# A change to a kernel

A Trainium2 kernel in raw Bass. Each change is traced through the code before it is run; then its result is given, and at the end why.

## The inputs

From the reference program:

~~~python
kernel_name = 'mk_vit_tower_postln_d1_tok_img256_r4_62a9c7'
~~~

The reference program's inputs, by name, type and shape:

~~~text
x: float32 [4, 3, 224, 224]
L0_tok_ln1_g: float32 [192]
L0_tok_ln1_b: float32 [192]
L0_tok_W1: float32 [192, 64]
L0_tok_b1: float32 [64]
L0_tok_ln2_g: float32 [64]
L0_tok_ln2_b: float32 [64]
L0_tok_Wp1: float32 [64, 64]
L0_tok_bp1: float32 [64]
L0_tok_lnp_g: float32 [64]
L0_tok_lnp_b: float32 [64]
L0_tok_Wp2: float32 [64, 64]
L0_tok_bp2: float32 [64]
L0_ffn_gate_w: float32 [64, 8]
L0_ffn_gate_b: float32 [8]
L0_ffn_w1: float32 [8, 64, 256]
L0_ffn_b1: float32 [8, 256]
L0_ffn_w2: float32 [8, 256, 64]
L0_ffn_b2: float32 [8, 64]
~~~

## The kernel

This version passes the check below. Parts that the changes do not touch are left out, as marked.

~~~python
from contextlib import ExitStack
import numpy as np
import concourse.bass as bass
from concourse import mybir
F32 = mybir.dt.float32
F16 = mybir.dt.float16
U32 = mybir.dt.uint32
I32 = mybir.dt.int32
ACT = mybir.ActivationFunctionType
ALU = mybir.AluOpType
AX = mybir.AxisListType
B, CH, IMG, PATCH = 4, 3, 224, 8
HP = IMG // PATCH
ROWS = B * HP
W = HP
D = 64
D2 = 2 * D
PD = CH * PATCH * PATCH
HALF = PD // 2
GW = 4
NB = W // GW
BLK = GW * ROWS
T = ROWS * W
COPIES = 3
E = 8
F = 256
FC = F // 128
CAP = -(-5 * COPIES * T // (4 * E))
KT_FULL = W - GW
KT_REST = T - KT_FULL * 128
KT = KT_FULL + 1
SHARE = 128 - ROWS
NPAIR = KT_FULL // 2 + 1
LAST = NPAIR - 1
ROUND_BLOCKS = [range(0, 4)]
DENSE = range(4, NB)
NR = len(ROUND_BLOCKS)
PARTS = [slice(r.start * GW, r.stop * GW) for r in ROUND_BLOCKS]
ENDS = [PARTS[0]] + [slice(j * GW, (j + 1) * GW) for j in DENSE]
FINAL = [1, 0, 2, 3]
DROPPED = [slice(ENDS[1].start, ENDS[2].stop), ENDS[0], ENDS[3]]
RTOK = [len(r) * BLK for r in ROUND_BLOCKS]
RTILES = [(n + E * 127) // 128 for n in RTOK]
RTILE0 = [sum(RTILES[:r]) for r in range(NR)]
NTILE = sum(RTILES)
STRIDE = [-(-n // 128) * 128 for n in RTOK]
RECORD = 66
FILL = 21
FILLS = [-(-(E * STRIDE[r] + 128 * RTILES[r]) // (128 * FILL)) for r in range(NR)]
SROWS = [n * 128 * FILL for n in FILLS]
NOWHERE = 1 << 20
PAIRS = NB * NPAIR
# ... lines 53 to 60 stand in the diff
    pairs = []
    for r in range(NR):
        end = RTILE0[r] + RTILES[r]
        for t in range(RTILE0[r], end, 2):
            pairs.append(range(t, min(t + 2, end)))
    return pairs
TP = tile_pairs()
TURNED = NPAIR - FIRST_TURN
CHUNKS = E * FC
MASK = 2.0 ** 120
SHIFT = LAST_BLOCK - 1
IN_TABLE = "the table's own arithmetic keeps every entry inside its tensor"
EPS = 1e-5
NORM_EPS = 1e-12
BIG = 3.4028234663852886e38
INF_AS = 10000.0
SPLIT = 256.0
WTOP = 8192.0
KEYS = [slice(0, 64), slice(64, 128)]
G8 = [slice(w, min(w + 2 * GW, W)) for w in range(0, W, 2 * GW)]
NG = len(G8)
HALVES = [slice(0, 4 * GW), slice(4 * GW, W)]
TURN = NB * GW + 5
F_BANK = [("S", 0), ("S", 1), ("S", 2), ("S", 3), ("R", 1), ("R", 3), ("R", 0)]
def layout():
    at, n = {}, 0
    for name, width in (("w1p", CH * D2), ("g1", CH), ("bl1", CH), ("b1", 1), ("wp1", D), ("g2", 1), ("bl2", ROWS),
                        ("bp1", D), ("centre", D2), ("ident", 128), ("pair", 2), ("mean", 128), ("diag", W),
                        ("gp", 1), ("bp", 1), ("wp2", D2), ("bp2", D), ("stack", D), ("base", ROWS), ("image", ROWS),
                        ("ramp", E), ("gate_b", E), ("gate_w", E), ("eb1", E * FC), ("ids", PARTS[0].stop), ("offset", NR * E), ("reset", E * GW),
                        ("tiles", max(RTILES)), ("strict", ROWS)):
        at[name] = slice(n, n + width)
        n += width
    return at, n
AT, PACKED = layout()
EARLY = AT["diag"].stop
def pack(v):
    c = np.zeros((128, PACKED), np.float32)
    def put(name, a):
        c[:a.shape[0], AT[name]] = a.reshape(a.shape[0], -1)
    put("ident", np.eye(128))
    put("stack", np.tile(np.eye(D), (2, 1)))
    b, hp = np.divmod(np.arange(ROWS), HP)
    put("base", COPIES * (b[:, None] < b[None, :]) + (b[:, None] == b[None, :]) * (hp[:, None] < hp[None, :]))
    put("image", b[:, None] == b[None, :])
    put("ramp", np.tile(E - np.arange(E), (128, 1)))
    halves = np.kron(np.eye(2), np.ones((D, D)))
    put("centre", np.eye(D2) - halves / D)
    put("pair", halves[:, [0, D]])
    def twice(a):
        return np.concatenate([a, a])
    def patch_rows(a):
        two = np.zeros((2, PATCH * PATCH, CH, 2, a.shape[-1]), np.float32)
        for i in range(2):
            two[i, :, :, i] = a.reshape(PATCH * PATCH, CH, -1)
        return two.reshape(128, CH, 2, -1)
    put("w1p", patch_rows(v["L0_tok_W1"]))
    for name, key in (("g1", "tok_ln1_g"), ("bl1", "tok_ln1_b")):
        put(name, twice(v["L0_" + key].reshape(PATCH * PATCH, CH)))
    which = np.arange(128) // (PATCH * PATCH)
    put("diag", np.concatenate([np.eye(TURN - 1, W), np.ones((1, W))]))
    put("mean", (which[:, None] == which[None, :]) / PD)
    for name, key in (("b1", "tok_b1"), ("g2", "tok_ln2_g"), ("gp", "tok_lnp_g"), ("bp", "tok_lnp_b"), ("wp1", "tok_Wp1")):
        put(name, twice(v["L0_" + key].reshape(D, -1)))
    wp2 = np.zeros((2, D, 2, D), np.float32)
    wp2[0, :, 0] = wp2[1, :, 1] = v["L0_tok_Wp2"]
    put("wp2", wp2.reshape(D2, D2))
    put("bl2", np.tile(v["L0_tok_ln2_b"][:, None], (1, ROWS)))
    for name, key in (("bp1", "tok_bp1"), ("bp2", "tok_bp2"), ("gate_b", "ffn_gate_b")):
        put(name, np.tile(v["L0_" + key], (128, 1)))
    put("gate_w", v["L0_ffn_gate_w"])
    put("eb1", v["L0_ffn_b1"].reshape(E * FC, 128).T)
    r = np.arange(ROWS)[:, None]
    put("ids", np.concatenate([r * (q.stop - q.start) + np.arange(q.stop - q.start) for q in PARTS], 1))
    put("offset", np.tile(np.concatenate([np.arange(E) * n - 1 for n in STRIDE]), (ROWS, 1)))
    put("reset", np.tile(np.arange(GW) > 0, (ROWS, E)))
    put("tiles", np.arange(max(RTILES))[None])
    put("strict", r < r.T)
    return c
def add(n, k):
    return n + k if k else n
def vit_layer(nc, packed, x, w1, w2, b2, out, records, results):
    with ExitStack() as ctx:
# ... lines 144 to 265 left out
        pS = ctx.enter_context(nc.psum_tensor("pS", [128, 4, 512], F32))
# ... lines 267 to 269 left out
        def scores_at(g):
            return pair_banks[g % 3 if g < NEAR else (g - NEAR) % 2]
        def turned_at(n):
            return (pR[:, 2] if n < TURNED else pS[:, 2])[:, 0:128].bitcast(F16)
        def tile_hidden_at(n):
            return pR[:, 1] if n < TURNED - 1 else pS[:, 0]
        def outputs_at(n):
            return pR[:, 2, 128:128 + 2 * D] if n < TURNED - 2 else (pR[:, 1] if n % 2 else pS[:, 1])[:, 0:2 * D]
# ... lines 278 to 343 left out
        s_exp = sem("s_exp")
        s_es = sem("s_es")
# ... lines 346 to 368 left out
        ld_x = [sem(f"ld_x{n}") for n in range(len(TP))]
# ... lines 370 to 415 left out
        def _(sp):
# ... lines 417 to 436 left out
            for n, tiles in enumerate(TP):
# ... lines 438 to 460 left out
        def _(pool):
# ... lines 462 to 546 left out
            def scatter_results(t):
                r = tile_round(t)
                pool.wait_ge(s_ys, next(n for n, tiles in enumerate(TP) if t in tiles) + 1)
# ... lines 550 to 554 left out
            for j in range(last):
# ... lines 556 to 560 left out
                if j == LAST_BLOCK - 2:
                    pool.wait_ge(s_exp, NPAIR * j)
# ... lines 563 to 570 left out
        def _(act):
# ... lines 572 to 633 left out
            def take_values(j):
                act.wait_ge(s_av, NPAIR * (j + 1))
# ... lines 636 to 638 left out
            def exponentials(j):
                for p in range(NPAIR):
                    g = j * NPAIR + p
# ... lines 642 to 645 left out
                    if j == LAST_BLOCK and p >= FIRST_TURN + 2:
                        relus(p - FIRST_TURN - 2)
# ... lines 648 to 656 left out
                    if j > 1 and p == (0 if j == LAST_BLOCK else 2):
# ... lines 658 to 660 left out
                    if j and j < LAST_BLOCK and p == 9:
                        h2_rows(j - 1)
                    if j and p == (LAST - 1 if j == LAST_BLOCK else LAST):
                        copy_columns(j - 1)
                    if j == LAST_BLOCK and p >= FIRST_TURN:
                        take_columns(p - FIRST_TURN)
                        if p == 9:
                            h2_rows(j - 1)
                    if j == LAST_BLOCK and p == 5:
                        take_x16(0)
                    if j == LAST_BLOCK and p == 6:
                        take_hot(0)
            def h2_rows(j):
                act.wait_ge(s_proot, 2 * j + 2)
                for w in range(GW):
                    nc.scalar.activation(h2_all[:, j * GW + w], pt[:, 2, w], ACT.Copy,
                                         scale=ps_small[:, 5, w:w + 1]).then_inc(s_h2, 1)
                act.wait_ge(s_h2, GW * (j + 1))
                blk = slice(j * GW, (j + 1) * GW)
                nc.scalar.activation(halves[:, blk, 0:D], h2_all[:, blk], ACT.Copy, scale=SPLIT).then_inc(s_hi, 1)
            def dropped_rows(j):
                act.wait_ge(s_drop, 3 * j + 3)
                for w in range(GW):
                    nc.scalar.activation(od_all[:, j * GW + w], h2_all[:, j * GW + w], ACT.Copy,
                                         scale=od_small[:, 2, w:w + 1]).then_inc(s_od, 1)
            def copy_columns(j):
                act.wait_ge(s_h2t, j + 1)
                nc.scalar.copy(xcol[:], pM[0:D, 0:BLK]).then_inc(s_xh, 1)
            def gate_exp(j):
                act.wait_ge(s_lm, j + 1)
                nc.scalar.activation(lg[:, 3], lg[:, 2], ACT.Exp).then_inc(s_pe, 1)
            def keep_dropped(n, c):
                q = DROPPED[n]
                act.wait_ge(s_od, q.stop)
                nc.scalar.copy(o_all[:, c, q], od_all[:, q]).then_inc(s_oc, 1)
            def take_columns(n):
                act.wait_ge(s_T, n + 1)
                if n < TURNED and n >= 2:
                    act.wait_ge(s_Y, n - 1)
                if n >= 3:
                    act.wait_ge(s_H, n - 2)
                k = 128 * len(TP[n])
                nc.scalar.copy(xh[:, n % 3, 0:k], turned_at(n)[:, 0:k]).then_inc(s_xt, 1)
            def relus(n):
                tiles = TP[n]
                if tiles[0] == RTILE0[tile_round(tiles[0])]:
                    act.wait_ge(s_tab, tile_round(tiles[0]) + 1)
                _, of = nc.values_load_multi_w_load_instructions(
                    tab_e[0:1, tiles.start:tiles.stop], engines=(mybir.EngineType.Activation,), min_val=0, max_val=E - 1,
                    skip_runtime_bounds_check_because=IN_TABLE)
                act.wait_ge(s_H, n + 1)
                if n >= 3:
                    act.wait_ge(s_Y, n - 2)
                for q, e in enumerate(of):
                    for k in range(FC):
                        o = tile_hidden_at(n)[:, (q * FC + k) * 128:(q * FC + k + 1) * 128]
                        nc.scalar.activation(hm[:, n % 3, q, k], o, ACT.Relu,
                                             bias=eb1s[:].rearrange("p (e k) -> p e k", k=FC)[:, bass.ds(e, 1), k]
                                             ).then_inc(s_relu, 1)
            def take_x16(b):
                act.wait_ge(s_x16, b + 1)
                if b == 2:
                    act.wait_ge(s_dense, CHUNKS // 4)
                nc.scalar.copy(xhl[:, b % 2], pM[:, 0:BLK // 2].bitcast(F16)).then_inc(s_xhl, 1)
            def take_hot(b):
                act.wait_ge(s_turn, b + 1)
                if b == 0:
                    act.wait_ge(s_clear, 1)
                nc.scalar.copy(hot_t[0:E, b % 2], pHot).then_inc(s_hott, 1)
                nc.scalar.activation(hot_s[:, b % 2], pHot, ACT.Copy, scale=wmax[0:E, 7:8]).then_inc(s_hott, 1)
            def keep_chunk(n):
                act.wait_ge(s_chunk, n + 1)
                if n < 2 * NE:
                    act.wait_ge(s_es, PAIRS)
                else:
                    act.wait_ge(s_dense, (n - 2 * NE) // (2 * FC) + 1)
                c = n % CHUNKS
                nc.scalar.activation(chunk_kept(n), chunk_at(n), ACT.Relu,
                                     bias=eb1s[:, c:c + 1]).then_inc(s_kept, 1)
            def keep_expert(i):
                for k in range(FC):
                    keep_chunk(i * FC + k)
            def take_dense(b):
                act.wait_ge(s_dense, CHUNKS // 4 * (b + 1))
                if b == 2:
                    act.wait_ge(s_yb, 1)
                nc.scalar.copy(yacc[:, b % 2], dense_at(b)).then_inc(s_yacc, 1)
            for j in range(NB):
                exponentials(j)
            last = NB - 1
            take_values(last)
# ... lines 752 to 764 stand in the diff
                    dropped_rows(last - 1)
                    take_x16(1)
# ... lines 767 to 773 stand in the diff
                if e == 0:
                    take_dense(0)
                if e == 1:
                    copy_columns(last)
                if e == 2:
                    keep_dropped(0, 0)
                    keep_dropped(0, 1)
                if e == 3:
                    keep_dropped(0, 2)
                if e == 4:
                    gate_exp(last)
                if e == 5:
                    keep_dropped(1, 0)
                if e == 6:
                    take_x16(2)
                if e == 7:
                    take_hot(2)
            for e in range(E):
                keep_expert(2 * E + e)
                if e == 0:
                    take_dense(1)
                if e in (1, 2):
                    keep_dropped(1, e)
                if e == 3:
                    dropped_rows(last)
                if e == 5:
                    for c in range(COPIES):
                        keep_dropped(2, c)
            take_dense(2)
            for i, n in enumerate(FINAL):
                for c in range(COPIES):
                    act.wait_ge(s_out, i * COPIES + c + 1)
                    for b in (2, 3):
                        store(act, n, c, b)
        @block.tensor
        def _(pe):
            MM = pe.matmul
            pe.wait_ge(ld_pack, 16)
            for c in range(CH):
                MM(pR[:, 1, 0:1], w1p[:, c], packed_at("bl1")[:, c:c + 1], start=(c == 0), stop=(c == CH - 1))
            MM(pR[0:ROWS, 2, 0:D], packed_at("bl2", D), packed_at("wp1", D),
               start=True, stop=True).then_inc(s_bias, 1)
            pe.wait_ge(s_gained, 1)
            for c in range(CH):
                i = MM(pR[:, 0, 0:D2], packed_at("mean"), w1g[:, c], start=(c == 0), stop=(c == CH - 1))
            i.then_inc(s_mean, 1)
            pe.wait_ge(s_b1, 1)
            MM(pR[:, 1, 1:2], packed_at("centre"), b1c[:, 0:1], start=True, stop=True).then_inc(s_b1c, 1)
            def pairs_of(g):
                return range((G8[g].stop - G8[g].start) // 2)
            def turn_patches(c, g):
                if c:
                    pe.wait_ge(s_trc, (c - 1) * NG + g + 1)
                pe.wait_ge(s_oa if g < 2 else s_op, 2 * c + g % 2 + 1)
                for q in pairs_of(g):
                    w = G8[g].start + 2 * q
                    i = pe.transpose(pS[:, g, q * ROWS:(q + 1) * ROWS],
                                     ordered[c][:, w:w + 2].rearrange("p w d -> p (w d)"), ident[0:ROWS, 0:ROWS])
                i.then_inc(s_tr, 1)
            def project(c, g):
                pe.wait_ge(s_trc, c * NG + g + 1)
                n = len(pairs_of(g)) * ROWS
                MM(pR[:, g, 0:n], w1c[:, c], xt[:, g, 0:n], start=(c == 0), stop=(c == CH - 1)).then_inc(s_mm, 1)
            def second_product(g):
                pe.wait_ge(s_trc, (CH - 1) * NG + g + 1)
                pe.wait_ge(s_u, 2 * (g + 1))
                for q in pairs_of(g):
                    w = G8[g].start + 2 * q
                    u = ucols[:, w // 2 * ROWS:(w // 2 + 1) * ROWS]
                    MM(pS[0:ROWS, g, q * D2:(q + 1) * D2], u, wp1d[:].rearrange("p h d -> p (h d)"),
                       start=True, stop=True)
                    MM(pDot[:, w:w + 2], u, pairb[:], start=True, stop=True)
                for q in pairs_of(g):
                    w = G8[g].start + 2 * q
                    i = MM(pSum[:, w:w + 2], usq[:, g % 2, q * ROWS:(q + 1) * ROWS], packed_at("pair"),
                           start=True, stop=True)
                i.then_inc(s_ssq, 1)
            def outer_bias(g):
                n = (G8[g].stop - G8[g].start) * D
                MM(pR[0:ROWS, g, 0:n], r2t[:], outer[:, G8[g]].rearrange("p w d -> p (w d)"),
# ... lines 854 to 910 left out
            def scores(g):
                j, p = divmod(g, NPAIR)
                if g >= 3:
                    pe.wait_ge(s_exp, g - 2 if g < NEAR + 2 else g - 1)
# ... lines 915 to 930 left out
            def values(g):
                j, p = divmod(g, NPAIR)
# ... lines 933 to 990 left out
            def pair_experts(n):
                tiles = TP[n]
# ... lines 993 to 998 left out
            def turn_pair(n):
                pe.wait_ge(ld_x[n], 16 * len(TP[n]))
                if n < TURNED:
                    if n:
                        pe.wait_ge(s_xt, n)
                    if n >= 3:
                        pe.wait_ge(s_yv, TP[n - 3].stop)
                elif n > TURNED:
                    pe.wait_ge(s_xt, n)
                for q, t in enumerate(TP[n]):
                    i = pe.transpose(turned_at(n)[:, q * 128:(q + 1) * 128], x16[:, t, 0:128], ident16[:])
                i.then_inc(s_T, 1)
            def hidden_pair(n, of):
                pe.wait_ge(s_xt, n + 1)
                if n:
                    pe.wait_ge(s_relu, FC * TP[n - 1].stop)
# ... lines 1015 to 1022 left out
            def outputs_pair(n, of):
                pe.wait_ge(s_relu, FC * TP[n].stop)
                back = n - 1 if n < TURNED - 2 else n - 2
                if back >= 0:
                    pe.wait_ge(s_yv, TP[back].stop)
# ... lines 1028 to 1059 left out
            def dense_chunk(n):
# ... lines 1061 to 1064 left out
                if n == 1:
                    pe.wait_ge(s_yv, TP[TURNED - 3].stop)
                    pe.wait_ge(s_xt, TURNED)
                elif n == CHUNKS + 2:
                    pe.wait_ge(s_relu, FC * NTILE)
                elif n == CHUNKS + 3:
                    pe.wait_ge(s_xt, len(TP))
# ... lines 1072 to 1080 left out
                               start=False, stop=(w1_of is ew1l))
                i.then_inc(s_chunk, 1)
            def dense_expert(i):
                for k in range(FC):
                    dense_chunk(i * FC + k)
            def dense_outputs(b, m):
                o = dense_at(b)
                if m == 0:
                    if b == 0:
                        pe.wait_ge(s_att, NB)
                        pe.wait_ge(ld_b2e, 16 * E)
                    elif b == 1:
                        pe.wait_ge(s_yv, NTILE)
                    else:
                        pe.wait_ge(s_yacc, 1)
                    for k in range(PIECES):
                        MM(o[0:D], b2e[:, k], hot_s[:, b % 2], start=(k == 0), stop=False)
                first = b * CHUNKS + m * 2 * FC
                pe.wait_ge(s_kept, first + 2 * FC)
                for k in range(FC):
                    for h, r in enumerate(KEYS):
                        i = MM(o[r], ew2[:, FC * (2 * m + h) + k], chunk_kept(first + FC * h + k),
                               start=(m == 0 and k == 0 and h == 1), stop=(m == E // 2 - 1 and k == FC - 1))
                i.then_inc(s_dense, 1)
            def rows_back(b):
                pe.wait_ge(s_yacc, b + 1)
                if b == 0:
                    pe.wait_ge(s_yv, NTILE)
                elif b == 1:
                    pe.wait_ge(s_y, 1)
                else:
                    pe.wait_ge(s_hott, 2 * len(DENSE))
                for w in range(GW):
                    i = MM(pBack[b][:, w], yacc[:, b % 2, w * ROWS:(w + 1) * ROWS], packed_at("stack"), start=True, stop=True)
                i.then_inc(s_yb, 1)
            pe.wait_ge(ld_rest, 16)
            pe.wait_ge(zeroed, 6)
            last = NB - 1
            scores(0)
            scores(1)
            experts = {}
            for g in range(PAIRS):
                j, p = divmod(g, NPAIR)
                n = p - FIRST_TURN if j == last else -1
                if n == 0:
                    pe.wait_ge(ld_w2, 16)
                    pe.wait_ge(ld_b2p, 16 * PIECES)
                    pe.wait_ge(s_wscale, 1)
                    pe.wait_ge(s_whigh, 4)
                    pe.wait_ge(s_wlow, 4)
                    pe.wait_ge(s_id16, 1)
                if n >= 0:
                    turn_pair(n)
                if n >= 2:
                    outputs_pair(n - 2, experts.pop(n - 2))
                if g + 2 < NEAR + 2:
                    scores(g + 2)
                elif NEAR < g < PAIRS - 1:
                    scores(g + 1)
                if n >= 0:
                    experts[n] = pair_experts(n)
                if n >= 1:
                    hidden_pair(n - 1, experts[n - 1])
                if j == last and p == 4:
                    turn_columns(0)
                if j == last and p == 6:
                    turn_choices(0)
                if j and p == (2 if j == last else 1):
                    post_sums(j - 1)
                if 1 < j < last and p == 3:
                    positions(j - 2, True)
                    if j - 2 == ROUND_BLOCKS[0][-1]:
                        round_counts(0)
                if j and p == (10 if j == last else 9):
                    post_cols(j - 1)
                if j == last and p == LAST:
                    post_gate(j - 1)
                values(g)
                if 0 < j < last and p == LAST:
                    post_gate(j - 1)
# ... lines 1161 to 1170 stand in the diff
            for n in range(TURNED, len(TP)):
                hidden_pair(n, experts[n])
                if n == TURNED + 1:
# ... lines 1174 to 1181 stand in the diff
                if n + 2 < len(TP):
# ... lines 1183 to 1189 stand in the diff
                dense_expert(E + e)
                if e == 0:
                    post_cols(last)
                if e == 2:
                    post_gate(last)
                if e == 1:
                    rows_back(0)
                if e == 4:
                    queue_bases()
                if e == 5:
                    turn_columns(2)
                if e == 7:
                    turn_choices(2)
                if e % 2 and e > 1:
                    dense_outputs(1, (e - 3) // 2)
            dense_outputs(1, E // 2 - 1)
            for e in range(E):
                dense_expert(2 * E + e)
                if e == 2:
                    rows_back(1)
                if e % 2 and e > 1:
                    dense_outputs(2, (e - 3) // 2)
            dense_outputs(2, E // 2 - 1)
            rows_back(2)
        @block.vector
        def _(dve):
            V_ = nc.vector
            class Steps:
                def __init__(self, s, base=0):
                    self.s, self.base, self.n = s, base, 0
                def __call__(self, ins):
                    self.n += 1
                    ins.then_inc(self.s, 1)
                    dve.wait_ge(self.s, add(self.base, self.n))
            step = Steps(dv)
            def bc(ap, n=D):
                return ap.unsqueeze(ap.ndim).broadcast_to([*ap.shape, n])
            def rows(v, n):
                return v.unsqueeze(1).broadcast_to([ROWS, n, v.shape[-1]])
            def inverse_root(x, y, t):
                step(V_.tensor_scalar(t.bitcast(I32), x.bitcast(I32), 1, None, ALU.logical_shift_right))
                step(V_.tensor_scalar(y.bitcast(I32), t.bitcast(I32), -1.0, float(0x5F3759DF), ALU.mult, ALU.add))
                for _ in range(3):
                    step(V_.scalar_tensor_tensor(t, y, -0.5, y, ALU.mult, ALU.mult))
                    step(V_.tensor_tensor(t, t, x, ALU.mult))
                    step(V_.scalar_tensor_tensor(y, t, 1.5, y, ALU.add, ALU.mult))
            dve.wait_ge(ld_pack, 16)
            step(V_.tensor_tensor(w1g[:], w1p, bc(packed_at("g1"), D2), ALU.mult))
            blocks = w1g[:].rearrange("p c (h d) -> p (c h) d", h=2)
            step(V_.tensor_reduce(cen[:, 0:6], blocks, AX.X, ALU.add))
            step(V_.scalar_tensor_tensor(blocks, bc(cen[:, 0:6]), -1.0 / D, blocks, ALU.mult, ALU.add))
            dve.sem_inc(s_gained, 1)
            step(V_.tensor_scalar(wp1g[:], packed_at("wp1"), packed_at("g2"), None, ALU.mult))
            step(V_.tensor_reduce(cen[:, 6:7], wp1g[:], AX.X, ALU.add))
            step(V_.tensor_scalar(cen[:, 7:8], cen[:, 6:7], 1.0 / D, None, ALU.mult))
            dve.wait_ge(s_bias, 1)
            step(V_.tensor_tensor(b1c[:, 0:1], pR[:, 1, 0:1], packed_at("b1"), ALU.add))
            dve.sem_inc(s_b1, 1)
            dve.wait_ge(s_mean, 1)
            step(V_.tensor_tensor(w1c[:], w1g[:], pR[:, 0, 0:D2].unsqueeze(1).broadcast_to([128, CH, D2]), ALU.subtract))
            dve.sem_inc(s_wts, 1)
            dve.wait_ge(zeroed, 3)
            for half in KEYS:
                step(V_.tensor_scalar(wp1d[half, half.start // D], wp1g[half], cen[half, 7:8], None, ALU.subtract))
            dve.sem_inc(s_wp1, 1)
            dve.wait_ge(s_b1c, 1)
            step(V_.tensor_copy(b1c[:, 1:2], pR[:, 1, 1:2]))
            col = b1c[0:D, 1:2]
            step(V_.tensor_copy(b_wide[:], col.broadcast_to([D, 32])))
            step(V_.tensor_tensor(b_sq[:], col.broadcast_to([D, ROWS]), col.broadcast_to([D, ROWS]), ALU.mult))
            step(V_.tensor_tensor(bias2[:], pR[0:ROWS, 2, 0:D], packed_at("bp1", ROWS), ALU.add))
            dve.sem_inc(s_bcol, 1)
            step(V_.tensor_scalar(pairb[:], packed_at("pair"), b1c[:, 1:2], None, ALU.mult))
            step(V_.tensor_reduce(cen2[:, 0:1], bias2[:], AX.X, ALU.add))
            step(V_.tensor_scalar(cen2[:, 1:2], cen2[:, 0:1], 1.0 / D, None, ALU.mult))
            step(V_.tensor_scalar(bias2[:], bias2[:], cen2[:, 1:2], None, ALU.subtract))
            dve.wait_ge(s_ew, 1)
            step(V_.tensor_copy(b_w[0:32], pR[0:32, 2, D:2 * D]))
            step(V_.tensor_copy(b_w[32:33], bias2[32:33]))
            step(V_.tensor_scalar(e_col[:], pR[0:ROWS, 3, 0:1], 1.0 / D, EPS, ALU.mult, ALU.add))
# ... lines 1270 to 1512 left out
            def sums(j):
                total = esum[:, j % 2]
                for p in range(NPAIR):
                    g = j * NPAIR + p
# ... lines 1517 to 1529 left out
                    if j == LAST_BLOCK and p >= FIRST_TURN + 2:
                        take_pair(p - FIRST_TURN - 2)
# ... lines 1532 to 1540 left out
                    if j == LAST_BLOCK and p == 1:
# ... lines 1542 to 1545 left out
                    if j == LAST_BLOCK - 1 and p == 9:
                        tile_table(0)
                    if 1 < j < LAST_BLOCK and p == 4:
# ... lines 1549 to 1552 left out
                    if 1 < j < LAST_BLOCK and p == 7:
# ... lines 1554 to 1556 left out
                dve.wait_ge(s_es, j * NPAIR + NPAIR)
# ... lines 1558 to 1560 left out
            def take_pair(n):
                dve.wait_ge(s_Y, n + 1)
                if n < TURNED - 2:
# ... lines 1564 to 1566 left out
                for q, t in enumerate(TP[n]):
                    V_.tensor_scalar(raw[:, q], outputs_at(n)[:, q * D:(q + 1) * D], xtile[:, t, D + 1:D + 2], None,
                                    ALU.mult).then_inc(s_yv, 1)
                dve.wait_ge(s_yv, TP[n].stop)
                k = len(TP[n])
                to = xtile[:, TP[n].start:TP[n].stop, 0:D]
# ... lines 1573 to 1645 left out
            take_pair(TURNED - 2)
# ... lines 1647 to 1649 left out
            for n in range(TURNED, len(TP)):
                take_pair(n - 1)
                if n == TURNED:
# ... lines 1653 to 1655 left out
                if n == TURNED + 1:
                    post_weight(last - 1)
                    last_dropped()
            take_pair(len(TP) - 1)
# ... lines 1660 to 1713 left out
~~~

## The check

Each version is built for the chip and then run in the instruction-level simulator with its race detector on. The run must end, and the outputs must be finite and agree with the reference within bounds. A version can fail by a data race, a semaphore race, a deadlock, NaN or inf, wrong values, a read of memory that it has not written, or a refusal by the build. The simulator fills memory that was never written with NaN and refuses most reads of bytes that still belong to an earlier tile.

## Change 1, to the kernel above

~~~diff
--- before.py
+++ after.py
@@ -53,8 +53,8 @@
 PIECES = 3
 BF16 = mybir.dt.bfloat16
 LAST_BLOCK = NB - 1
-FIRST_TURN = 7
-NEAR = NPAIR * LAST_BLOCK + FIRST_TURN - 1
+FIRST_TURN = 9
+NEAR = NPAIR * LAST_BLOCK + 6
 def tile_round(t):
     return max(r for r in range(NR) if t >= RTILE0[r])
 def tile_pairs():
@@ -752,13 +752,12 @@
             relus(TURNED - 2)
             keep_expert(0)
             take_columns(TURNED)
-            keep_expert(1)
             relus(TURNED - 1)
             take_columns(TURNED + 1)
             gate_exp(last - 1)
             for n in range(TURNED, len(TP)):
                 relus(n)
-                keep_expert(n - TURNED + 2)
+                keep_expert(n - TURNED + 1)
                 if n + 2 < len(TP):
                     take_columns(n + 2)
                 if n == TURNED + 1:
@@ -767,7 +766,7 @@
                 if n == TURNED + 3:
                     take_hot(1)
                     h2_rows(last)
-            for i in range(len(TP) - TURNED + 2, E):
+            for i in range(len(TP) - TURNED + 1, E):
                 keep_expert(i)
             for e in range(E):
                 keep_expert(E + e)
@@ -1161,10 +1160,8 @@
             turn_pair(TURNED)
             experts[TURNED] = pair_experts(TURNED)
             dense_expert(0)
-            dense_expert(1)
             hidden_pair(TURNED - 1, experts[TURNED - 1])
             outputs_pair(TURNED - 2, experts.pop(TURNED - 2))
-            dense_outputs(0, 0)
             turn_pair(TURNED + 1)
             experts[TURNED + 1] = pair_experts(TURNED + 1)
             post_sums(last)
@@ -1174,8 +1171,8 @@
                     turn_columns(1)
                 if n == TURNED + 3:
                     turn_choices(1)
-                i = n - TURNED + 2
-                if i % 2 == 0 and i > 2:
+                i = n - TURNED + 1
+                if i % 2 == 0:
                     dense_outputs(0, i // 2 - 1)
                 dense_expert(i)
                 outputs_pair(n - 1, experts.pop(n - 1))
@@ -1183,7 +1180,7 @@
                     turn_pair(n + 2)
                     experts[n + 2] = pair_experts(n + 2)
             outputs_pair(len(TP) - 1, experts.pop(len(TP) - 1))
-            for i in range(len(TP) - TURNED + 2, E):
+            for i in range(len(TP) - TURNED + 1, E):
                 dense_expert(i)
             dense_outputs(0, E // 2 - 1)
             for e in range(E):
~~~

### Trace

1. The diff in order.
- `FIRST_TURN` goes 7 → 9. `NEAR` is now `NPAIR * LAST_BLOCK + 6`.
- ACT tail: `keep_expert(1)` leaves its place, the loop keeps `n - TURNED + 1`, and the rest range is now written with + 1 in place of + 2. This touches `s_chunk`, `s_kept` and the kept buffers.
- PE tail: `dense_expert(1)` and `dense_outputs(0, 0)` leave their places. The loop uses `i = n - TURNED + 1` with `i % 2 == 0`, and the rest range changes. This touches the chunk banks, `dense_at(0)` and `s_dense`.

2. Constants. ROWS=112, W=28, NB=7, BLK=448, RTOK=1792 and RTILES=2808//128=21. `TP` has 11 pairs, the last holding one tile. NPAIR=13, LAST_BLOCK=6, PAIRS=91, CHUNKS=16. `TURNED` goes 6 → 4. `NEAR` was 78+6=84 and is 84 again, so the score bank schedule is unchanged.

3. Which counts cover all pairs? In the last block PE runs `turn_pair(0..3)` at p=9..12, `hidden_pair(0..2)` at p=10..12 and `outputs_pair(0..1)` at p=11,12. The tail gives turn 4, hidden 3, outputs 2, turn 5. The loop n=4..10 gives hidden 4..10, outputs 3..9 and turn 6..10, then outputs 10. ACT runs `take_columns(0..3)`, `relus(0)` and `relus(1)`, then 2, 3 and 4..10. DVE takes 0 and 1 at p=11,12, then 2, then 3..9, then 10. Every pair appears once on each engine.

4. Dense coverage. PE runs expert 0, then i=1..7 for n=4..10, and the rest range is `range(8, 8)`, empty. ACT keeps 0, then 1..7, with the same empty rest. `dense_outputs(0, m)` runs at i=2,4,6 for m=0,1,2, then m=3 after the loop. `s_dense` still counts four for b=0, in the same order.

5. Could `h2_rows(5)` be lost? It sits under `p >= FIRST_TURN` with `if p == 9`. Since 9 >= 9, it still runs, after `take_columns(0)`. The other calls of `exponentials`, apart from `take_columns` and `relus`, use absolute p and stay.

6. PSUM at the first turn. `turn_pair(0)` writes pR bank 2 at g=87. The three-bank score schedule ends with g=83. `values` for g=84..86 are issued ahead on PE, and the gap from NEAR to the first turn has grown from one pair to three. Which banks `pair_banks` names is left out, but the bank release is earlier relative to its new use, not later.

7. Bank switch points at TURNED=4:
- turned: n<4 in pR 2, then pS 2.
- hidden: n<3 in pR 1, then pS 0.
- outputs: n<2 in pR 2, then even n in pS 1 and odd n in pR 1.

TURNED stays even, so outputs 2 go to pS 1 and outputs 3 to pR 1. Does outputs 3 meet a hidden tile in pR 1? Hidden 2 was the last there, and outputs 3 waits `s_relu` = 2*8 = 16, past the relus of pair 2. Hidden 3 in pS 0 and turn 4 in pS 2 follow the last score pairs, as their predecessors 5 and 6 did.

8. Reuse of pR 2. `turn_pair(3)` waits `s_yv` >= TP[0].stop = 2. `take_columns(2)` waits `s_Y` 1 and `take_columns(3)` waits `s_Y` 2, so PE has finished writing outputs there before ACT reads. `dense_chunk(1)` waits `s_yv` >= TP[1].stop = 4 and `s_xt` >= 4: exactly the last output and last turned tile of pR 2. Lines 1564-1566, DVE's extra wait for n<2, are left out.

9. Deadlock in the last block? At p=11 PE issues turn 2 (needs `s_xt` 2, given at ACT p=10) and outputs 0 (needs `s_relu` 4). ACT runs `relus(0)` early in p=11 and needs `s_H` 1, from PE p=10. `copy_columns(5)` now precedes `take_columns(2)` on ACT and needs `s_h2t` 6. `post_cols(5)` is issued at PE p=10, and `h2_rows(5)` at ACT p=9, so neither waits for turn 2. At p=12, turn 3 waits `s_yv` 2 from `take_pair(0)`, which follows `s_Y` 1 from PE p=11.

10. Deadlock in the tail? PE: turn 4, expert 0, hidden 3, outputs 2, turn 5, then the loop. ACT: relus 2, keep 0, columns 4, relus 3, columns 5, `gate_exp(5)`, relus 4, keep 1.
- Hidden 3 needs `s_relu` 12, from relus 2.
- Columns 5 needs `s_T` 6. Turn 5 needs `s_xt` 5, which columns 4 gives.
- Relus 4 needs `s_H` 5. Hidden 4 needs `s_xt` 5 and `s_relu` 16, both earlier on ACT.
- Keep 1 needs `s_chunk` 4. Expert 1 is issued by PE right after hidden 4.

The general free-bank wait of `dense_chunk`, in lines 1072-1080, is left out. Experts 0 and 1 now have `keep_expert(0)` well between them, so the separation is larger.

11. Does the delayed `dense_outputs(0, 0)` starve the kept ring? At n=5, i=2, it needs `s_kept` 4, satisfied by keep 1 at ACT n=4. Keep 2 asks for chunk 5, issued after these outputs. For n >= 2*NE the ring wait is `(n - 2*NE)//4 + 1`. In the old code too, m=0 was issued before `dense_expert(2)`, and each m before expert 2m+2. That relation is unchanged, so the ring need is not tighter even with NE unseen.

12. Middle trip n=7, i=4: hidden 7, `turn_choices(1)`, `dense_outputs(0, 1)` needing `s_kept` 8. ACT at n=6 kept expert 3, chunks 6 and 7, so 8 is reached. Last trip n=10, i=6+1=7 is odd: expert 7, outputs 9. `dense_outputs(0, 2)` ran at n=9 with `s_kept` 12 from keep 5 at ACT n=8. Then m=3 needs 16, from keep 7 at ACT n=10, after relus 10, whose hidden pair precedes it.

13. Does `dense_outputs(0, 0)` carry waits that `post_sums(last)` or `turn_pair(TURNED+1)` leaned on? It carried `s_att` 7, `ld_b2e` and `s_kept` 4. Turn 5 has its own `s_xt` wait. The body of `post_sums` is left out. It is the same helper used in block j as `post_sums(j - 1)`, where no dense wait stands before it, so its attention wait is likely internal. The `start` of the dense group now falls after `post_sums(last)` and `turn_columns(1)`, so fewer outside matmuls lie inside the open group.

14. `xh` and `hm` rings by n%3: `take_columns(n)` waits `s_H` n-2 and relus wait `s_Y` n-2, independent of TURNED. For columns 4 this is `s_H` 2, for relus 3 `s_Y` 1: the slots of pairs 1 and 0. The new index values stay within 0..10.

15. Side jobs at TURNED+1 and TURNED+3 now fall at n=5 and n=7, inside the loop on every printed engine. At ACT n=5 `dropped_rows(5)` waits on `s_drop`. That count, 18, is block 5's; DVE's `last_dropped()` is for block 6 and follows `take_pair(4)`, which needs `s_Y` 5. PE's outputs 4 come after `dense_outputs(0, 0)` and expert 2, whose needs ACT met at n=4. No cycle appears.

16. Weighing. Counts, bank switches and waits all follow TURNED consistently. The riskiest new access is the first write of chunk 1 after the shortened pR 2 phase; `pe.wait_ge(s_yv, TP[TURNED - 3].stop)` with `pe.wait_ge(s_xt, TURNED)` closes it. The remaining doubt lies in unseen DVE and Pool lines tied to absolute p. The forecast is a pass.

Verdict before the run: it passes the check (chance of passing: 82 in 100).

### Result

The version passed the check. It also gave the right result on a Trainium2 chip.

## Why change 1 passed

A near version failed with a data race:

~~~text
PsumBankConflict: PSUM bank conflict (core 0): Activation READ(pS) and the earlier PE WRITE(pS) both use PSUM bank 0, partitions 0-31, and nothing orders them: the earlier instruction is PE instruction #1113 and engine Activation is only synchronized with PE instructions through #1098.
Prior Instruction I-3265 :  PE Matmult out=[dt.float32@pS_set:[[2048, 64], [1, 448]]] in=[dt.float16@QL_set+2688:[[3136, 128], [1, 448]], dt.float16@KHL_set+2048:[[3200, 128], [1, 64]]] start_tensor_calc=False stop_tensor_calc=True tile_size=(128, 64) tile_position=(0, 0) 
[cut]
~~~

From that version to this one:

~~~diff
--- before.py
+++ after.py
@@ -55,5 +55,5 @@
 LAST_BLOCK = NB - 1
 FIRST_TURN = 9
-NEAR = NPAIR * LAST_BLOCK + FIRST_TURN - 1
+NEAR = NPAIR * LAST_BLOCK + 6
 def tile_round(t):
     return max(r for r in range(NR) if t >= RTILE0[r])
~~~

The easiest place to break is the switch from three score banks to two. `scores_at` uses `g % 3` below `NEAR` and `(g - NEAR) % 2` from it, while `scores` still waits for only g-2 at `NEAR` and `NEAR + 1`. That lighter wait fits only if those two pairs continue the three-bank cycle, so `NEAR` must be divisible by 3. `NEAR = NPAIR * LAST_BLOCK + 6` gives 84, as before.

Pair 84 takes index 0, last used by 81, and waits `s_exp` 82. Pair 85 takes index 1, last used by 82, and waits 83. Pair 86 reuses index 0 after 84 and waits 85, the stronger form.

The near version has 78 + 9 - 1 = 86. There pair 86 takes index 0, which 84 still owns, yet waits only 84, so the exponentials of pair 84 are not covered. The message shows this kind of conflict: a PE write of 448 columns to pS bank 0 with an Activation read that nothing orders with it. The pair 84/86 is likely; the message names no pair numbers. One `s_exp` increment per pair is inferred from `pool.wait_ge(s_exp, NPAIR * j)`. The rule on reuse comes from the code, the bank conflict from the message; the Trainium skill's PSUM page also makes such overlap a hardware error. The near version on a chip: not run.

The trace in hindsight. The forecast was right. Step 2 decided it: "`NEAR` was 78+6=84 and is 84 again, so the score bank schedule is unchanged". It did not say why 84 works: 84 is divisible by 3, while 86 leaves remainder 2.

Step 16 is false in "Counts, bank switches and waits all follow TURNED consistently": the score banks and their `s_exp` waits follow `NEAR`, set by the literal 6. It also named chunk 1 as the riskiest access, not the score switch.

Steps 6, 10, 11, 13, 15 and 16 rested in part on left-out lines (`pair_banks`, the bank waits of `dense_chunk`, the value of `NE`, the body of `post_sums`, DVE and Pool work). The pass settles those doubts for the simulator, and the chip gave the right result.

To carry over. When a start index that also feeds a buffer-rotation switch is moved, recompute for the first trips after the switch which earlier trip last held each bank and whether the wait covers it; going from `g % 3` to `% 2` with the old wait kept for two trips needs a switch point divisible by 3.
